# A change to a kernel

A Trainium2 kernel in raw Bass. Each change is traced through the code before it is run; then its result is given, and at the end why.

## The inputs

From the reference program:

~~~python
kernel_name = 'mk_gps_d1_gnn_r8_de25e9'
~~~

The reference program's inputs, by name, type and shape:

~~~text
x: float32 [2500, 256]
src: int32 [80000]
dst: int32 [80000]
L0_gnn_W_l: float32 [256, 256]
L0_gnn_W_r: float32 [256, 256]
L0_gnn_att: float32 [4, 64]
L0_gnn_bias: float32 [256]
L0_gnn_gamma: float32 [256]
L0_gnn_beta: float32 [256]
L0_mix_W_qk: float32 [2, 256, 256]
L0_mix_b_qk: float32 [2, 256]
L0_mix_W_v: float32 [256, 256]
L0_mix_b_v: float32 [256]
L0_mix_gamma: float32 [256]
L0_mix_beta: float32 [256]
L0_ffn_gate_w: float32 [256, 8]
L0_ffn_gate_b: float32 [8]
L0_ffn_w1: float32 [8, 256, 1024]
L0_ffn_b1: float32 [8, 1024]
L0_ffn_w2: float32 [8, 1024, 256]
L0_ffn_b2: float32 [8, 256]
~~~

## The kernel

This version passes the check below. Parts that the changes do not touch are left out, as marked.

~~~python
from contextlib import ExitStack
import concourse.bass as bass
from concourse import mybir
F32 = mybir.dt.float32
BF16 = mybir.dt.bfloat16
I32 = mybir.dt.int32
I16 = mybir.dt.int16
U32 = mybir.dt.uint32
ALU = mybir.AluOpType
ACT = mybir.ActivationFunctionType
AX = mybir.AxisListType
P = 128
NODES, DIM = 2500, 256
HEADS, HEAD = 4, 64
EDGES = 80000
TILES = -(-NODES // P)
# ... lines 17 to 20 left out
PASSES = -(-NODES // SPAN)
SUBS = GROUPS + PASSES
G = 4
QUADS = SUBS // G
RUN = 8
SUBS_RUN = RUN * G
RUNS = QUADS // RUN
RING = 2 * RUN
TURNS = QUADS // RING
CHUNKS = -(-SUBS // P)
SUBS_PAD = CHUNKS * P
QUAD_EDGES = G * P
ROW = DIM + HEADS
ROW3 = 3 * DIM
# ... lines 35 to 39 left out
assert GROUPS * P == EDGES and QUADS * G == SUBS and RUNS * RUN == QUADS and TURNS * RING == QUADS
BIG = 1e30
EXPERTS, FF = 8, 1024
CAP = -(-5 * NODES // (4 * EXPERTS))
FCH = FF // P
CT = -(-CAP // 4)
CTS = [CT, CT, CT, CAP - 3 * CT]
# ... lines 47 to 53 stand in the diff
def settle(eng, m):
    eng.sem_inc(m.met, 1)
class Chain:
    def __init__(self, eng, sem, base):
        self.eng, self.sem, self.base, self.n = eng, sem, base, 0
    def step(self, ins, settled=None):
# ... lines 60 to 62 left out
        if settled:
            settle(self.eng, settled)
# ... lines 65 to 68 left out
def sem_set(nc, ctx, prefix, names):
    sems = {}
    for name in names.split():
        if name[-1] == "*":
            sems[name[:-1]] = [semaphore(nc, ctx, f"{prefix}_{name[:-1]}{i}") for i in range(2)]
        else:
            sems[name] = semaphore(nc, ctx, f"{prefix}_{name}")
    return sems
def semaphore(nc, ctx, name):
    if isinstance(ctx, list):
        ctx.append(nc.alloc_semaphore(name=name))
        return ctx[-1]
    return ctx.enter_context(nc.semaphore(name))
# ... lines 82 to 85 left out
def memory(nc, ctx):
    m = Memory()
    def sb(name, shape, dt=F32):
        return ctx.enter_context(nc.sbuf_tensor(name, shape, dt))
    def dram(name, shape, dt=F32):
        return nc.dram_tensor(name, shape, dt, kind="Internal").ap()
# ... lines 92 to 107 left out
    m.links = sb("links", [1, 4, SUBS_PAD], BF16)
    m.keep = sb("keep_cols", [P, QUADS])
    m.final = sb("final_rows", [P, TILES], I32)
    m.bank = [ctx.enter_context(nc.psum_tensor(f"bank{i}", [P, 512], F32)) for i in range(8)]
# ... lines 112 to 116 left out
    m.constants = ctx.enter_context(nc.semaphore("constants"))
    m.prepared = ctx.enter_context(nc.semaphore("prepared"))
    m.weights_in = [ctx.enter_context(nc.semaphore(f"weights_in{q}")) for q in range(2)]
    m.met = ctx.enter_context(nc.semaphore("met"))
    m.loaded = [ctx.enter_context(nc.semaphore(f"att_loaded{r}")) for r in range(4)]
    m.gathered = [ctx.enter_context(nc.semaphore(f"att_gathered{r}")) for r in range(RING)]
    m.shifted = ctx.enter_context(nc.semaphore("lam_shifted"))
    m.d_xl = dram("d_xl", (PAD, ROW))
    m.d_xr = dram("d_xr", (PAD, ROW3), BF16)
# ... lines 126 to 132 stand in the diff
        return ctx.enter_context(nc.sbuf_tensor(name, shape, dt))
# ... lines 134 to 141 stand in the diff
    m.key_max = sb("lambda_key_max", [P, DIM])[:, :]
    m.drow = sb("e_drow", [P, 4, QUAD_EDGES], BF16)
    m.xr = sb("e_xr", [P, 4, ROW3], BF16)
    m.used = [0, 0]
def ring_view(m, half, partitions, *shape, dt=F32):
# ... lines 147 to 149 left out
    at = m.used[half]
    m.used[half] += n
    assert m.used[half] <= EARLY * G * ROW
    flat = m.ring[:, half * EARLY * G:(half + 1) * EARLY * G, :].rearrange("p n c -> p (n c)")
    view = flat[0:partitions, at:at + n]
# ... lines 155 to 162 stand in the diff
    m.w1 = sb("w1_rows", [P, 2, 2, FF])
    m.w2 = sb("w2_rows", [P, 2, FCH, DIM])
    m.b1 = sb("b1_cols", [P, 2, FCH])
    m.b2 = sb("b2_cols", [P, 2, 2])
def rstd_pool(pool, out, var, halves):
    return pool.tensor_tensor(out, var, halves, ALU.pow)
def survey(nc, ctx, m, a):
    sb = lambda name, shape, dt=F32: ctx.enter_context(nc.sbuf_tensor(name, shape, dt))
    s = sem_set(nc, m.front, "sur", "ends att blank ones ident tri ids iotas later zeros half var rstd xn aug chain "
# ... lines 172 to 180 stand in the diff
    eids = sb("p_eids", [P, EXPERTS], I32)
    att_raw = sb("p_att_raw", [P, DIM])
    att_lin = sb("p_att_lin", [P, DIM])
    wa = sb("p_wa", [P, 2, DIM])
# ... lines 185 to 201 left out
    passed = sb("n_passed", [PASSES, 2, SUBS_PAD], BF16)
# ... lines 203 to 230 left out
    links = sb("n_links", [P, 4, CHUNKS])
    links_t = sb("n_links_t", [4 * CHUNKS, P], BF16)
# ... lines 233 to 238 left out
    st = sb("a_st", [P, 2, 4, 6])
    mv = sb("a_mv", [P, TILES, 2])
    ve = sb("a_ve", [P, TILES])
    rs = sb("a_rs", [P, TILES])
# ... lines 243 to 249 stand in the diff
    ps_rk = [m.bank[0], m.bank[1], m.bank[2], m.bank[3]]
    ps_ends = [m.bank[4], m.bank[5]]
    ps_turn = [m.bank[4], m.bank[5]]
    ps_walk = m.bank[6][:, 256:256 + 3 * CHUNKS].rearrange("p (c k) -> p c k", k=3)
# ... lines 254 to 262 left out
    def by_sub(column):
        return column.unsqueeze(2).to_broadcast([P, CHUNKS, P])
    with nc.Block() as block:
        @block.sync
        def _(sp):
# ... lines 268 to 282 left out
            sp.wait_ge(s["blank"], 1)
# ... lines 284 to 286 left out
            for h in range(2):
                for i, vec in ((3, a.b_qk[1, :]), (0, a.mix_gamma), (1, a.mix_beta), (2, a.b_qk[0, :])):
                    sp.dma_start(m.cols[:, h, i:i + 1], vec[h * P:h * P + P].unsqueeze(1)).then_inc(m.constants, 16)
            sp.dma_start(m.bk_row[:, :], a.b_qk[1, :].unsqueeze(0)).then_inc(m.constants, 16)
            sp.dma_start(m.bv[:, :], a.b_v.partition_broadcast(P)).then_inc(m.constants, 16)
            for t, vec in ((m.bias, a.bias), (m.gamma, a.gamma), (m.beta, a.beta)):
                sp.dma_start(t[:, :], vec.partition_broadcast(P)).then_inc(m.constants, 16)
            for h in range(2):
                sp.dma_start(m.gate_w[:, h, :], a.gate_w[h * P:h * P + P, :]).then_inc(m.constants, 16)
# ... lines 296 to 315 stand in the diff
                if n == 14:
                    sp.wait_ge(s["tables"], 2)
                    sp.dma_start(m.d_rows.rearrange("(c p) e -> p c e", p=P), rows[:, :, :]).then_inc(s["stored"], 16)
            sp.wait_ge(s["tables"], 3)
            sp.dma_start(m.links[0:1, :, :].rearrange("o k (c p) -> o (k c) p", p=P), links_t[:, :]).then_inc(s["stored"], 16)
            sp.wait_ge(s["base"], 1)
            for r in range(4):
                sp.wait_ge(stored_r[r], 16)
            sp.wait_ge(s["stored"], 32)
            settle(sp, m)
            for k in range(4):
# ... lines 327 to 337 stand in the diff
                cols = slice(4 * b, 4 * b + 4)
                pool.wait_ge(s["var"], b + 1)
                rstd_pool(pool, rs[:, cols], ve[:, cols], neghalf[:, :]).then_inc(s["rstd"], 1)
            def edges_of(table, out, chunks, landed):
                for c in chunks:
                    pool.indirect_dma_start(out[:, c, :], None, table.rearrange("(g e) -> g e", e=P),
                                            bass.IndirectOffsetOnAxis(ap=row_of[:, c:c + 1], axis=0)).then_inc(landed, 16)
            def first_rows():
                pool.wait_ge(s["taken"], 2)
                for r in range(4):
                    pool.wait_ge(stored_l[r], 16 * FOURS)
                settle(pool, m)
                for i in range(EARLY * G):
                    pool.indirect_dma_start(m.ring[:, i, :], None, m.d_xl, bass.IndirectOffsetOnAxis(
                        ap=m.idx[:, i:i + 1], axis=0)).then_inc(m.gathered[i // G], 16)
            pool.memset(m.ones[:, :], 1.0).then_inc(s["ones"], 1)
            pool.memset(m.ident[:, :], 0.0).then_inc(s["ones"], 1)
            pool.memset(m.x[:, TILES - 1, :], 0.0).then_inc(s["blank"], 1)
# ... lines 356 to 369 left out
            pool.memset(m.keep[:, :], 1.0).then_inc(s["zeros"], 1)
# ... lines 371 to 375 left out
            pool.memset(held[:, :, :], 0.0).then_inc(s["zeros"], 1)
            pool.memset(join[:, :], 0.0).then_inc(s["zeros"], 1)
            roots(1)
            pool.wait_ge(s["places"], 1)
            edges_of(a.src, src_i, range(0, 3), s["fetched"])
            roots(2)
            edges_of(a.src, src_i, range(3, CHUNKS), s["fetched"])
            edges_of(a.dst, dst_i, range(0, 2), s["gathered"])
            roots(3)
            edges_of(a.dst, dst_i, range(2, CHUNKS), s["gathered"])
            roots(4)
# ... lines 387 to 393 stand in the diff
            ch = Chain(dve, s["chain"], 0)
            def variances(b):
                tiles = range(4 * b, 4 * b + 4)
                dve.wait_ge(fill[b], 16 if b < FOURS - 1 else 32)
                for n in tiles:
                    dve.bn_stats(st[:, b % 2, n % 4, :], m.x[:, n, :]).then_inc(s["norm"], 1)
                for n in tiles:
                    dve.wait_ge(s["norm"], 8 * b + n % 4 + 1)
                    dve.bn_aggr(mv[:, n, :], st[:, b % 2, n % 4, :]).then_inc(s["norm"], 1)
                dve.wait_ge(s["norm"], 8 * b + 8)
                dve.tensor_scalar(ve[:, 4 * b:4 * b + 4], mv[:, 4 * b:4 * b + 4, 1], LN_EPS, None, ALU.add).then_inc(s["var"], 1)
            def normals(b):
                dve.wait_ge(s["rstd"], b + 1)
                for n in range(4 * b, 4 * b + 4):
                    dve.tensor_scalar(m.xn[:, n, 0:DIM], m.x[:, n, :], mv[:, n, 0:1], rs[:, n:n + 1],
                                      ALU.subtract, ALU.mult).then_inc(s["xn"], 1)
            def remainder(n):
# ... lines 411 to 420 stand in the diff
                dve.wait_ge(s["keys"], n + 1)
                if n == 0:
                    dve.tensor_copy(m.key_max[:, :], m.keys[:, 0, :]).then_inc(s["peak"], 1)
# ... lines 424 to 426 left out
            def passes():
                dve.wait_ge(s["iotas"], 3)
                dve.tensor_copy(number[:, :], number_i[:, :]).then_inc(s["chain"], 1)
                dve.tensor_scalar(limit[:, :], number_i[:, :], float(SPAN), None, ALU.mult).then_inc(s["chain"], 1)
                dve.tensor_scalar(hit[:, :, :], turn_i[:, :, :], 0.0, None, ALU.is_equal).then_inc(s["chain"], 1)
                dve.tensor_copy(m.lane[:, :], ids[:, 0:1, 0]).then_inc(s["chain"], 1)
                dve.wait_ge(s["ends"], 16)
                dve.tensor_copy(ends[:, :], ends_i[:, :]).then_inc(s["chain"], 1)
                dve.wait_ge(s["chain"], 4)
                dve.tensor_reduce(turn[:, :], hit[:, :, :], AX.X, ALU.add).then_inc(s["chain"], 1)
                dve.tensor_scalar(quadrant[:, :], m.lane[:, :], float(SPAN), None, ALU.is_ge).then_inc(s["chain"], 1)
                dve.wait_ge(s["chain"], 7)
                dve.tensor_copy(lanes[:, :, :], turn[:, :].unsqueeze(2).to_broadcast([PASSES, G, SPAN])).then_inc(s["chain"], 1)
                dve.tensor_copy(pair[:, 1:2], turn[:, 0:1]).then_inc(s["pair"], 1)
                ch.n = 8
            def score_weights():
                dve.wait_ge(s["att"], 16)
                dve.tensor_scalar(att_lin[:, :], att_raw[:, :], 0.2, None, ALU.mult).then_inc(s["scaled"], 1)
                dve.wait_ge(weights[0], 32)
                dve.wait_ge(s["scaled"], 1)
                for h in range(2):
                    dve.tensor_tensor(wa[:, h, :], w_l[:, h, 0:DIM], att_lin[:, :], ALU.mult).then_inc(s["wa"], 1)
                for h in range(2):
                    dve.wait_ge(s["wa"], h + 1)
                    dve.tensor_reduce(w_l[:, h, DIM:ROW], wa[:, h, :].rearrange("p (h c) -> p h c", h=HEADS), AX.X, ALU.add).then_inc(s["aug"], 1)
            def first_subs():
                dve.wait_ge(s["endsps"], 1)
# ... lines 454 to 463 left out
                dve.tensor_scalar(passed[:, 0, :], sub_i[:, :], first_at[:, 0:1], None, ALU.is_ge).then_inc(s["passed"], 1)
                dve.tensor_scalar(passed[:, 1, :], quad_i[:, :], first_at[:, 0:1], None, ALU.is_ge).then_inc(s["passed"], 1)
            def places():
                dve.wait_ge(s["walkps"], 1)
# ... lines 468 to 470 left out
                dve.tensor_scalar(row_of[:, :], place[:, :], float(GROUPS - 1), None, ALU.min).then_inc(s["places"], 1)
            def held_lanes():
                dve.wait_ge(s["walkps"], 2)
                dve.tensor_scalar(m.base[:, :], ps_base, float(LAST_BASE), None, ALU.min).then_inc(s["base"], 1)
                ch.step(dve.tensor_copy(held_at[:, :], ps_held))
                dve.wait_ge(s["zeros"], 1)
                dve.tensor_tensor(m.keep[:, 1:QUADS], held_at[:, 1:QUADS], held_at[:, 0:QUADS - 1], ALU.is_equal)
                ch.step(dve.tensor_scalar(upto[:, :], tile_i[:, :], quadrant[:, 0:1], None, ALU.add))
            def count_quads(b):
                for n in range(4 * b, 4 * b + 4):
                    if n >= 4:
                        dve.wait_ge(s["wa"], 2 + n - 3)
                    dve.tensor_scalar(junk2[:, n % 4, :], held_at[:, :], upto[:, n:n + 1], 0.0, ALU.is_le, ALU.add,
                                      accum_out=times[:, n:n + 1]).then_inc(s["wa"], 1)
            def final_rows():
                dve.tensor_scalar(own[:, :], m.lane[:, 0:1].to_broadcast([P, TILES]), float(-P), None, ALU.add).then_inc(s["wa"], 1)
                dve.wait_ge(s["wa"], 2 + TILES + 1)
                dve.scalar_tensor_tensor(out=m.final[:, :], in0=times[:, :], scalar=float(P), in1=own[:, :],
                                         op0=ALU.mult, op1=ALU.add)
                dve.tensor_scalar(start[:, 0, :], walk[:, 0, :], float(SPAN), None, ALU.mult).then_inc(s["chain"], 1)
                dve.tensor_scalar(start[:, 1, :], walk[:, 2, :], float(LAST_BASE), float(SPAN), ALU.min, ALU.mult).then_inc(s["chain"], 1)
                dve.tensor_scalar(start[:, 2, :], walk[:, 1, :], float(-P), 1.0, ALU.mult, ALU.add).then_inc(s["chain"], 1)
                ch.n += 3
            def fixed_rows():
# ... lines 495 to 498 left out
                dve.tensor_copy(m.tile_ids[:, :, :], ids[:, :, :]).then_inc(s["fixed"], 1)
                dve.tensor_scalar(up[:, :], diag_i[:, :], 1.0, None, ALU.is_equal).then_inc(s["shifts"], 1)
                dve.tensor_scalar(up_first[:, :], diag_i[:, :], float(1 - P), None, ALU.is_equal).then_inc(s["shifts"], 1)
                dve.tensor_scalar(down[:, :], diag_i[:, :], -1.0, None, ALU.is_equal).then_inc(s["shifts"], 1)
                dve.tensor_scalar(down_last[:, :], diag_i[:, :], float(P - 1), None, ALU.is_equal).then_inc(s["shifts"], 1)
                dve.tensor_scalar(inner[:, :], end_i[:, :], 0.0, None, ALU.not_equal).then_inc(s["fixed"], 1)
                dve.wait_ge(s["fixed"], 2)
                dve.tensor_reduce(inner1[:, :], inner[:, :], AX.X, ALU.min).then_inc(s["fixed"], 1)
# ... lines 507 to 512 left out
                dve.tensor_copy(held[:, 0, 1:CHUNKS + 1], dst[:, :, P - 1]).then_inc(s["links"], 1)
                dve.tensor_copy(held[:, 1, 1:CHUNKS + 1], walk[:, 0, :]).then_inc(s["links"], 1)
            def source_rows():
                dve.wait_ge(s["fetched"], 16 * CHUNKS)
                dve.tensor_copy(src[:, :, :], src_i[:, :, :]).then_inc(s["turned"], 1)
            def span_offsets():
                dve.tensor_tensor(rel[:, :, :], dst[:, :, :], by_sub(start[:, 0, :]), ALU.subtract).then_inc(s["chain"], 1)
                dve.tensor_tensor(cyc[:, :, :], dst[:, :, :], by_sub(start[:, 2, :]), ALU.add).then_inc(s["chain"], 1)
# ... lines 521 to 529 left out
                dve.tensor_tensor(cyc[:, :, :], cyc[:, :, :], inside[:, :, :], ALU.mult).then_inc(s["turned"], 1)
                dve.tensor_tensor(rel[:, :, :], dst[:, :, :], by_sub(start[:, 1, :]), ALU.subtract).then_inc(s["chain"], 1)
# ... lines 532 to 534 left out
                dve.tensor_scalar(rel16[:, :, :], rel[:, :, :], -1.0, float(P), ALU.max, ALU.min).then_inc(s["tables"], 1)
                dve.wait_ge(s["zeros"], 4)
                dve.tensor_tensor(rows[:, :, 1:P], dst[:, :, 1:P], dst[:, :, 0:P - 1], ALU.not_equal).then_inc(s["chain"], 1)
# ... lines 538 to 540 left out
                dve.tensor_tensor(single[:, :], dst[:, :, 0], dst[:, :, P - 1], ALU.is_equal).then_inc(s["chain"], 1)
                dve.tensor_tensor(same[:, 0, :], ps_shift[:, 0, :], dst[:, :, 0], ALU.is_equal).then_inc(s["chain"], 1)
                dve.tensor_tensor(same[:, 1, :], ps_shift[:, 1, :], walk[:, 0, :], ALU.is_equal).then_inc(s["chain"], 1)
                ch.n += 3
                dve.wait_ge(s["chain"], ch.n)
                dve.tensor_tensor(join[:, 0:CHUNKS], same[:, 0, :], same[:, 1, :], ALU.mult).then_inc(s["links"], 1)
                dve.tensor_scalar(rows[:, :, 1:P], rows[:, :, 1:P], -BIG, None, ALU.mult).then_inc(s["chain"], 1)
# ... lines 548 to 556 left out
                dve.tensor_copy(m.idx[:, 0:half], ps_turn[0][:, :]).then_inc(s["taken"], 1)
                dve.tensor_copy(m.idx[:, half:SUBS_PAD], ps_turn[1][:, 0:SUBS_PAD - half]).then_inc(s["taken"], 1)
# ... lines 559 to 562 left out
                dve.tensor_tensor(links[:, 0, :], single[:, :], join[:, 0:CHUNKS], ALU.mult).then_inc(s["chain"], 1)
                dve.tensor_copy(links[:, 1, :], join[:, 0:CHUNKS]).then_inc(s["chain"], 1)
                ch.n += 2
                ch.step(dve.tensor_scalar(goes_on[:, :], ps_next, inner1[:, 0:1], None, ALU.mult))
                dve.tensor_tensor(links[:, 2, :], single[:, :], goes_on[:, :], ALU.mult).then_inc(s["chain"], 1)
                dve.tensor_copy(links[:, 3, :], goes_on[:, :]).then_inc(s["chain"], 1)
                ch.n += 2
                dve.wait_ge(s["chain"], ch.n)
                dve.tensor_scalar(links[:, :, :], links[:, :, :], -1.0, BIG, ALU.add, ALU.mult).then_inc(s["links"], 1)
# ... lines 572 to 576 left out
                dve.tensor_copy(links_t[:, :], ps_links).then_inc(s["tables"], 1)
# ... lines 578 to 639 left out
        def _(pe):
# ... lines 641 to 656 left out
            def shifts():
# ... lines 658 to 668 left out
            def turn_lanes():
                pe.wait_ge(s["turned"], 2)
                pe.wait_ge(s["taken"], 2)
                for c in range(CHUNKS):
                    last = pe.transpose(ps_turn[c // 4][:, c % 4 * P:c % 4 * P + P], cyc[:, c, :], m.ident[:, :])
                last.then_inc(s["turnps"], 1)
            def next_joins():
                pe.wait_ge(s["links"], 3)
                pe.matmul(ps_next, down[:, :], join[:, 0:CHUNKS], start=True, stop=False)
                pe.matmul(ps_next, down_last[:, :], join[:, 1:CHUNKS + 1], start=False, stop=True).then_inc(s["shiftps"], 1)
            def turn_links():
                pe.wait_ge(s["links"], 4)
                pe.transpose(ps_links, links[:, :, :].rearrange("p k c -> p (k c)"), m.ident[:, :]).then_inc(s["linksps"], 1)
# ... lines 682 to 695 left out
            def right_product(n):
# ... lines 697 to 699 left out
                if n >= 4:
                    pe.wait_ge(s["rest"], n - 3)
# ... lines 702 to 732 left out
            for n in range(TILES):
                right_product(n)
                if n == 6:
                    shifts()
# ... lines 737 to 744 left out
        def _(act):
            def rows_turned(n):
                act.wait_ge(s["xtps"], n + 1)
                act.copy(m.xnt[:, n, :], ps_x[n % 2][:, 0:DIM]).then_inc(s["xt"], 1)
# ... lines 749 to 760 stand in the diff
                    act.wait_ge(stored_l[n % 4], n // 4 * 16)
                act.copy(xl[:, n % 4, :], ps_l[n % 2][:, 0:ROW]).then_inc(s["xl"], 1)
                act.wait_ge(s["xl"], n + 1)
                settle(act, m)
# ... lines 765 to 776 left out
WEIGH_LAG = RUN + 3
CLOSE_LAG = WEIGH_LAG + 1
SPREAD_LAG = WEIGH_LAG - 1
STORE_LAG = CLOSE_LAG + 4
SHARED = QUADS - WEIGH_LAG
class Quad:
    def __init__(self, turn, slot):
        self.turn, self.slot = turn + slot // RING, slot % RING
        self.k = self.turn * RING + self.slot
        self.at = self.slot % RUN
        self.run = self.turn * 2 + self.slot // RUN
    def ago(self, n):
        return Quad(self.turn, self.slot - n)
    def of(self, n):
        return self.turn * (RING // n) + self.slot // n
    def known(self):
        return isinstance(self.k, int)
    def since(self, first):
        return not self.known() or self.k >= first
    def exists(self):
        return not self.known() or 0 <= self.k < QUADS
def over_quads(eng, body, behind=0):
    for slot in range(RING):
        body(Quad(0, slot))
    with eng.Fori(1, TURNS - 1) as turn:
        for slot in range(RING):
            body(Quad(turn, slot))
    for slot in range(RING + behind):
        body(Quad(TURNS - 1, slot))
# ... lines 806 to 812 stand in the diff
    xl = m.ring
    drow, xr = m.drow, m.xr
    sel = sb("e_sel", [P, 2, QUAD_EDGES], BF16)
    edge = sb("e_edge", [P, 2, G, DIM])
# ... lines 817 to 838 left out
    lam = sb("l_lam", [P, 2, DIM])
# ... lines 840 to 851 left out
    FOURS = TILES // 4
# ... lines 853 to 866 left out
    with nc.Block() as block:
        @block.sync
        def _(sp):
            def load(q):
                r = q.slot % 4
                if q.since(4):
                    sp.wait_ge(s["sel"], q.k - 3)
                    sp.wait_ge(s["edges"], q.k - 3)
                    settle(sp, m)
                base = sp.value_load(m.base[0:1, bass.ds(q.k, 1)], min_val=0, max_val=LAST_BASE)
                sp.dma_start(drow[:, r, :], m.d_rel[bass.ds(q.k * G, G), :].rearrange("g e -> (g e)").partition_broadcast(P)).then_inc(loaded[r], 16)
                sp.dma_start(xr[:, r, :], m.d_xr[bass.ds(base * SPAN, P), :]).then_inc(loaded[r], 16)
            def load_rows(q):
                p = q.slot // RUN
                if q.since(2 * RUN):
                    sp.wait_ge(s["tops"], q.run - 1)
                    settle(sp, m)
                subs = bass.ds(q.run * SUBS_RUN, SUBS_RUN)
                sp.dma_start(rows[:, p, :], m.d_rows[subs, :].unsqueeze(0).to_broadcast([HEADS, SUBS_RUN, ROWS])).then_inc(s["rows"][p], 16)
            def store(q):
                r = q.slot % 4
                sp.wait_ge(s["acc"], q.k + 1)
                settle(sp, m)
                sp.dma_start(m.d_hist[bass.ds(q.k * P, P), :], flat(acc[:, r, :, :])).then_inc(stored[r], 16)
            def reload(b):
                tiles = slice(4 * b, min(4 * b + 4, TILES - 1))
                if b == 0:
                    sp.wait_ge(sl["ctxps"], 1)
# ... lines 895 to 911 stand in the diff
        def _(pool):
            def quad(q):
                p = q.slot // RUN
                if q.at == 0 and not q.known():
                    pool.wait_ge(s["idx"], q.run - 1)
                if q.known() and q.k < EARLY:
                    return
                if q.since(RING):
                    pool.wait_ge(s["prod"], q.k - RING + 1)
                settle(pool, m)
                for g in range(G):
                    at = q.at * G + g
                    column = m.idx[:, q.k * G + g:q.k * G + g + 1] if q.known() else idx[p][:, at:at + 1]
                    pool.indirect_dma_start(xl[:, q.slot * G + g, :], None, m.d_xl, bass.IndirectOffsetOnAxis(
                        ap=column, axis=0)).then_inc(gathered[q.slot], 16)
                if q.known() and q.k == RING - 1:
                    pool.wait_ge(sl["var"], 2)
                    rstd_pool(pool, rs[:, :], ve[:, :], neghalf[:, :]).then_inc(sl["rstd"], 1)
            over_quads(pool, quad)
            pool.wait_ge(sl["mix"], 2)
            pool.tensor_tensor(m.b_mix[:, :], m.b_mix[:, :], m.beta[:, :], ALU.add).then_inc(sl["rowed"], 1)
            pool.wait_ge(sl["rowed"], 1)
            pool.wait_ge(sl["x"], 16 * (FOURS + 1))
            for b in range(FOURS):
                four = m.x[:, 4 * b:4 * b + 4, :]
                pool.tensor_tensor(four, four, m.b_mix[:, :].unsqueeze(1).to_broadcast([P, 4, DIM]), ALU.add)
        @block.vector
        def _(dve):
            dve.tensor_copy(att_relu, m.att_relu[:, :]).then_inc(s["fixed"], 1)
            dve.tensor_copy(lane_up, m.lane_up[:, :]).then_inc(s["fixed"], 1)
# ... lines 942 to 945 left out
            dve.memset(neghalf[:, :], -0.5).then_inc(sl["var"], 1)
            dve.wait_ge(s["init"], 4)
            dve.wait_ge(s["fixed"], 2)
            lamed = Chain(dve, sl["chain"], 0)
            def keys_less(b):
# ... lines 951 to 953 left out
                less = dve.tensor_tensor(keys, keys, ps_shift.unsqueeze(1).to_broadcast([P, 4, DIM]), ALU.add)
                if b < FOURS - 1:
                    less.then_inc(sl["less"], 1)
                else:
                    lamed.step(less)
                    dve.tensor_scalar(m.keys[:, TILES - 1, :], m.keys[:, TILES - 1, :], 0.0, None, ALU.min).then_inc(sl["less"], 1)
            def lambda_rows():
# ... lines 961 to 966 stand in the diff
                    lamed.step(dve.bn_stats(st[:, half, :], lam[:, half, :]), settled=m)
                    lamed.step(dve.bn_aggr(mv[:, half, :], st[:, half, :]))
                dve.tensor_scalar(ve[:, :], mv[:, :, 1], LN_EPS, None, ALU.add).then_inc(sl["var"], 1)
            def lambda_normal():
                dve.wait_ge(sl["rstd"], 1)
                lamed.step(dve.tensor_tensor(sc[:, :], rs[:, :], m.cols[:, :, 0], ALU.mult))
                for half in range(2):
                    lamed.step(dve.tensor_scalar(lam[:, half, :], lam[:, half, :], mv[:, half, 0:1], sc[:, half:half + 1],
                                                 ALU.subtract, ALU.mult))
                    dve.tensor_scalar(lam[:, half, :], lam[:, half, :], m.cols[:, half, 1:2], None, ALU.add).then_inc(sl["bn"], 1)
            def select(q):
                r, b = q.slot % 4, q.slot % 2
                dve.wait_ge(loaded[r], (q.of(4) + 1) * 32)
                if q.since(2):
                    dve.wait_ge(s["edges"], q.k - 1)
                dve.tensor_scalar(sel[:, b, :], drow[:, r, :], m.lane[:, 0:1], None, ALU.is_equal).then_inc(s["sel"], 1)
            def sum_edges(q):
                b = q.slot % 2
                dve.wait_ge(s["edges"], q.k + 1)
                dve.wait_ge(gathered[q.slot], (q.turn + 1) * 64)
                if q.since(2):
# ... lines 988 to 1004 left out
            def spread(q):
                b = q.slot % 2
                if q.since(2):
                    dve.wait_ge(s["agg"], q.k - 1)
                dve.tensor_tensor(selt[:, b, :, :], lane_up.unsqueeze(1).to_broadcast([P, G, P]),
                                  m.cyclic[:, bass.ds(q.k * G, G)].unsqueeze(2).to_broadcast([P, G, P]),
                                  ALU.is_equal).then_inc(s["selt"], 1)
            def add_sums(q):
# ... lines 1013 to 1019 left out
                if q.since(4):
                    dve.wait_ge(stored[r], q.of(4) * 16)
                dve.scalar_tensor_tensor(out=flat(acc[:, r, :, :]), in0=flat(before), scalar=m.keep[:, bass.ds(q.k, 1)],
                                         in1=ps_agg[q.slot % 2], op0=ALU.mult, op1=ALU.add).then_inc(s["acc"], 1)
            def share_weights(q):
                b = q.slot % 2
                dve.wait_ge(s["ex"], q.k + 1)
                dve.tensor_tensor(prod[:, b, 2:4, :, 0:HEAD], xl[:, q.slot * G + 2:q.slot * G + 4, 0:DIM].rearrange("p g (h c) -> p g h c", h=HEADS),
                                  prod[:, b, 2:4, :, HEAD:HCOLS].to_broadcast([P, 2, HEADS, HEAD]), ALU.mult).then_inc(s["shares"], 1)
            def linear(o):
                p = o.slot // RUN
                dve.wait_ge(s["score"], o.k + RUN)
                dve.tensor_tensor(score[:, p, :, :], score[:, p, :, :],
                                  xl[:, p * SUBS_RUN:(p + 1) * SUBS_RUN, DIM:ROW].rearrange("p i h -> p h i"), ALU.add).then_inc(s["lin"], 1)
            def scan_on(o):
                p = o.slot // RUN
                dve.wait_ge(s["turned"], o.run + 1)
                dve.wait_ge(s["rows"][p], (o.turn + 1) * 16)
                dve.tensor_tensor_scan(run[:, :], rows[:, p, 0:P], ps_turn, -BIG, ALU.add, ALU.max).then_inc(s["run"], 1)
            def scan_back(o):
                p = o.slot // RUN
                dve.wait_ge(s["run"], o.run + 1)
                dve.tensor_tensor_scan(top[:, back], rows[:, p, 1:PEN][:, back], run[:, back], -BIG, ALU.add, ALU.max).then_inc(s["top"], 1)
            def take_ends(o):
                p = o.slot // RUN
                dve.wait_ge(s["ends"], o.run + 1)
                dve.tensor_copy(heads[:, :, 1:SUBS_RUN + 1], ps_ends[:, 0:P].rearrange("p (h i) -> p h i", h=HEADS)).then_inc(s["heads"], 1)
                dve.tensor_copy(heads[:, :, 0:1], fwd[:, 1 - p, :, SUBS_RUN:SUBS_RUN + 1]).then_inc(s["heads"], 1)
            def chain_on(o):
                p = o.slot // RUN
                dve.wait_ge(s["heads"], 2 * o.run + 2)
                dve.wait_ge(s["links"], 2 * o.run + 2)
                dve.tensor_tensor_scan(flat(fwd[:, p, :, :]), flat(fwd_link[:, :, :]), flat(heads[:, :, :]), -BIG,
                                       ALU.add, ALU.max).then_inc(s["fwd"], 1)
                dve.tensor_tensor_scan(bwd[:, 0:P][:, back], flat(bwd_link[:, :, :])[:, back], ps_ends[:, P:2 * P][:, back], -BIG,
                                       ALU.add, ALU.max).then_inc(s["bwd"], 1)
# ... lines 1056 to 1061 left out
            def first_gap(o):
                dve.wait_ge(s["carried"], 2 * o.run + 2)
                dve.tensor_tensor(drop[:, :], carried[:, 0, :, 0], bwd[:, 0:P:SUBS_RUN], ALU.subtract).then_inc(s["drop"], 1)
# ... lines 1065 to 1074 left out
            def raise_more(o):
                p = o.slot // RUN
# ... lines 1077 to 1079 left out
            def less_tops(o):
                p = o.slot // RUN
                dve.wait_ge(s["topped"], o.run + 1)
                dve.tensor_tensor(flat(diff[:, p, :, :]), flat(score[:, p, :, :]), ps_turn, ALU.subtract).then_inc(s["diff"], 1)
# ... lines 1084 to 1086 left out
            def rescale(o):
                dve.wait_ge(s["fac"], o.run + 1)
                if o.since(1):
                    dve.wait_ge(s["acc"], o.k)
                dve.scalar_tensor_tensor(out=old[:, :, :], in0=ps_fac.unsqueeze(2).to_broadcast([P, HEADS, HCOLS]), scalar=1.0,
                                         in1=acc[:, 3, :, :], op0=ALU.add, op1=ALU.mult).then_inc(s["old"], 1)
            def quad(q):
                live = q.exists()
                o = q.ago(RUN + q.at)
                closing = o.exists() and q.since(RUN)
# ... lines 1097 to 1110 stand in the diff
                    select(q.ago(-2))
                if at == 2:
# ... lines 1113 to 1134 stand in the diff
                if at == 2:
# ... lines 1136 to 1141 stand in the diff
                    lambda_rows()
                if q.known() and q.k == CLOSE_LAG:
                    lambda_normal()
            for k in range(2):
# ... lines 1146 to 1148 left out
        def _(pe):
            def contexts(b):
# ... lines 1151 to 1154 left out
                if b == FOURS - 1:
                    last.then_inc(sl["ctxps"], 1)
            def query_weights():
                pe.wait_ge(sl["less"], FOURS)
                for half in range(2):
                    for inn in range(2):
                        last = pe.transpose(ps_wide[:, half * DIM + inn * P:half * DIM + inn * P + P],
                                            m.w_q[:, inn, half * P:half * P + P], m.ident[:, :])
                last.then_inc(sl["wqps"], 1)
            def turn_contexts():
                pe.wait_ge(sl["ctx"], 2)
                pe.wait_ge(sl["wq"], 1)
# ... lines 1167 to 1170 left out
                last.then_inc(sl["turnedps"], 1)
            def lambda_rows():
                pe.wait_ge(sl["turned"], 1)
# ... lines 1174 to 1177 left out
                last.then_inc(sl["lamps"], 1)
            def mix_weights():
                pe.wait_ge(sl["bn"], 2)
# ... lines 1181 to 1185 left out
                last.then_inc(sl["mixps"], 1)
            def mix_row():
                pe.wait_ge(sl["mix"], 1)
                for half in range(2):
                    last = pe.matmul(ps_wide[:, 0:DIM], m.cols[:, half, 2:3].to_broadcast([P, P]), lam[:, half, :], start=(half == 0), stop=(half == 1))
                last.then_inc(sl["mixps"], 1)
            def edges(q):
                r, b = q.slot % 4, q.slot % 2
                pe.wait_ge(loaded[r], (q.of(4) + 1) * 32)
# ... lines 1195 to 1198 left out
                for g in (2, 3, 0, 1):
# ... lines 1200 to 1203 left out
                    if g < 2:
                        if g == 0:
                            pe.wait_ge(gathered[q.slot], (q.turn + 1) * 64)
                        last = pe.matmul(out, m.ident[:, :], xl[:, q.slot * G + g, 0:DIM], start=False, stop=True)
                last.then_inc(s["edges"], 1)
            def turn_scores(o):
# ... lines 1210 to 1214 left out
                if o.known() and o.k == 0:
                    pe.wait_ge(sl["turned"], 1)
                pe.transpose(ps_turn, flat(score[:, p, :, :]), m.ident[:, :]).then_inc(s["turned"], 1)
            def take_ends(o):
                pe.wait_ge(s["top"], o.run + 1)
                if o.since(RUN):
                    pe.wait_ge(s["old"], o.run)
                pe.transpose(ps_ends[:, 0:P], top[:, P - 1:P], m.ident[:, :])
                pe.transpose(ps_ends[:, P:2 * P], top[:, 0:1], m.ident[:, :]).then_inc(s["ends"], 1)
# ... lines 1224 to 1251 left out
            def quad(q):
                o = q.ago(RUN + q.at)
                at = q.at if o.exists() and q.since(RUN) else None
# ... lines 1255 to 1286 left out
        def _(act):
# ... lines 1288 to 1308 left out
            def links(o):
# ... lines 1310 to 1343 left out
def node_update(nc, ctx, m, a):
    sb = lambda name, shape, dt=F32: ctx.enter_context(nc.sbuf_tensor(name, shape, dt))
    s = sem_set(nc, m.sems, "upd", "init row den share out neg_part low_e mixps hid joined stats1 aggr1 var1 rstd1 turned x1 stats2 aggr2 var2 rstd2 shift norm normps normt logits gex gexed oh posps gate_chain packed placed kept scattered")
    fetched = [m.sems.enter_context(nc.semaphore(f"upd_fetched{b}")) for b in range(TILES // 4)]
    bias, gamma, gate_w, gate_b = m.bias, m.gamma, m.gate_w, m.gate_b
    FOURS = TILES // 4
# ... lines 1350 to 1372 left out
    which = sb("u_which", [P, TILES])
    hot = sb("u_hot", [P, TILES, EXPERTS])
    before = sb("u_before", [P, TILES + 1, EXPERTS])
# ... lines 1376 to 1378 left out
    at = sb("u_at", [P, TILES])
# ... lines 1380 to 1388 left out
    def mix(n):
        return ps_mix[n // 4 % 2][n % 4 // 2][:, n % 2 * DIM:n % 2 * DIM + DIM]
    with nc.Block() as block:
# ... lines 1392 to 1474 left out
        def _(dve):
# ... lines 1476 to 1505 left out
            def places(b):
# ... lines 1507 to 1569 left out
            def shifts(b):
# ... lines 1571 to 1641 left out
def experts(nc, ctx, m, a):
    sb = lambda name, shape, dt=F32: ctx.enter_context(nc.sbuf_tensor(name, shape, dt))
# ... lines 1644 to 1659 left out
    with nc.Block() as block:
        @block.sync
        def _(sp):
            def load_rows(e):
                if e >= 4:
                    sp.wait_ge(s["out"], (e - 3) * 2)
                for j in range(4):
                    lo = e * CAP + j * CT
# ... lines 1668 to 1742 left out
        def _(act):
            def keep_rows(e):
                for half in range(2):
                    act.wait_ge(s["rowst"], e * 2 + 1 + half)
                    act.copy(rowst[:, e % 2, half, :], m.bank[half][:, 0:CAP]).then_inc(s["rowsb"], 1)
# ... lines 1748 to 1762 left out
        def _(dve):
            def tokens(e):
                q = e % 2
                dve.wait_ge(landed[e % 4], (e // 4 + 1) * 64)
                if e >= 2:
                    dve.wait_ge(s["stored"][q], e // 2 * 64)
# ... lines 1769 to 1773 left out
            def results(e, i):
# ... lines 1775 to 1779 left out
                dve.tensor_tensor(one, m.bank[6 + i][0:CT, :].rearrange("p (j c) -> p j c", j=2),
                                  rows[e % 4][0:CT, two, DIM + 1:DIM + 2].to_broadcast([CT, 2, DIM]), ALU.mult).then_inc(s["shared"], 1)
# ... lines 1782 to 1792 left out
                if e >= 2:
                    dve.wait_ge(s["stored"][q], e // 2 * 64)
                dve.tensor_tensor(out[0:CT, q, two, :], one, rows[e % 4][0:CT, two, HEAD_COLS:PACK], ALU.add).then_inc(s["out"], 1)
            dve.wait_ge(s["blank"], 4)
# ... lines 1797 to 1806 left out
def graph_block(nc, x, src, dst, W_l, W_r, att, bias, gamma, beta, W_qk, b_qk, W_v, b_v, mix_gamma, mix_beta,
# ... lines 1808 to 1812 left out
    a.gate_w, a.gate_b, a.w1, a.b1, a.w2, a.b2 = gate_w, gate_b, w1, b1, w2, b2
    with ExitStack() as whole:
        m = memory(nc, whole)
        m.sems = whole
# ... lines 1817 to 1823 stand in the diff
            nc.all_engine_barrier()
            with ExitStack() as buffers:
                attend(nc, buffers, m, a)
        with ExitStack() as back:
            back_memory(nc, back, m)
            for stage in (node_update, experts):
                with ExitStack() as buffers:
                    stage(nc, buffers, m, a)
def kernel(**inputs):
# ... lines 1833 to 1838 left out
    for name in _INS:
        a = _np.ascontiguousarray(inputs[name])
        arrays[f"in_{name}_dram"] = a
        args.append(nc.dram_tensor(f"in_{name}_dram", a.shape, _mybir.dt.from_np(a.dtype), kind="ExternalInput").ap())
    args.append(nc.dram_tensor("out_0_dram", (NODES, DIM), F32, kind="ExternalOutput").ap())
# ... lines 1844 to 1846 left out
~~~

## The check

Each version is built for the chip and then run in the instruction-level simulator with its race detector on. The run must end, and the outputs must be finite and agree with the reference within bounds. A version can fail by a data race, a semaphore race, a deadlock, NaN or inf, wrong values, a read of memory that it has not written, or a refusal by the build. The simulator fills memory that was never written with NaN and refuses most reads of bytes that still belong to an earlier tile.

## Change 1, to the kernel above

~~~diff
--- before.py
+++ after.py
@@ -47,7 +47,8 @@
 TRASH = EXPERTS * CAP
 HEAD_COLS = DIM + 4
 PACK = HEAD_COLS + DIM
-ZERO_ROWS = 4
+BLANKS = 2 * (TURNS - 2)
+BLANK = -(-(TRASH + 1) // (2 * BLANKS)) * 2
 EARLY = RING // 2
 LN_EPS = 1e-5
 CONSTANTS = 20 * 16
@@ -126,7 +127,7 @@
     m.d_rel = dram("d_rel", (SUBS_PAD, P), BF16)
     m.d_rows = dram("d_rows", (SUBS_PAD, ROWS))
     m.d_hist = dram("d_hist", (QUADS * P, ACC))
-    m.d_in = dram("d_in", (TRASH + ZERO_ROWS, PACK))
+    m.d_in = dram("d_in", (BLANK * BLANKS, PACK))
     return m
 def shared_memory(nc, ctx, m):
     def sb(name, shape, dt=F32):
@@ -134,8 +135,10 @@
     m.ring = sb("gathered_rows", [P, RING * G, ROW])
     m.cols = sb("lambda_cols", [P, 2, 4])
     m.keys = m.x
-    m.w_q = sb("lambda_w_q", [P, 2, DIM])[:, :, :]
-    m.w_v = sb("lambda_w_v", [P, 2, DIM])[:, :, :]
+    lambda_w = sb("lambda_w", [P, 4, DIM])
+    m.w_q = lambda_w[:, 0:2, :]
+    m.w_v = lambda_w[:, 2:4, :]
+    m.blank = lambda_w[:, :, :].rearrange("p k d -> p (k d)")[0:BLANK // 2, 0:PACK]
     m.ctxt = sb("lambda_ctxt", [P, 2, DIM + 1])[:, :, :]
     m.bv = sb("lambda_bv", [P, DIM])[:, :]
     m.bk_row = sb("lambda_bk_row", [1, DIM])[:, :]
@@ -155,8 +158,6 @@
     if dt == I32:
         view = view.bitcast(I32)
     return view if len(shape) == 1 else view.rearrange("p (a b) -> p a b", a=shape[0])
-def front_memory(nc, ctx, m):
-    m.zero = ctx.enter_context(nc.sbuf_tensor("zero", [P, ZERO_ROWS, PACK], F32))
 def back_memory(nc, ctx, m):
     def sb(name, shape, dt=F32):
         return ctx.enter_context(nc.sbuf_tensor(name, shape, dt))
@@ -172,9 +173,10 @@
                 "wa scaled norm fixed endsps passed walkps places shifts gathered fetched links shiftps turned turnps taken linksps tables stored "
                 "xtps xt right left hi keys rest mid xr xl peak base pair maxps peaks top topps bottom")
     FOURS = TILES // 4
+    RIGHTS = 8
     fill = [semaphore(nc, m.front, f"sur_fill{b}") for b in range(FOURS)]
     weights = [semaphore(nc, m.front, f"sur_weights{k}") for k in range(2)]
-    stored_r = [semaphore(nc, m.front, f"sur_stored_r{r}") for r in range(4)]
+    stored_r = [semaphore(nc, m.front, f"sur_stored_r{r}") for r in range(RIGHTS)]
     stored_l = [semaphore(nc, m.front, f"sur_stored_l{r}") for r in range(4)]
     lane = sb("p_lane", [P, P], I32)
     ids = sb("p_ids", [P, TILES, 2], I32)
@@ -243,7 +245,7 @@
     neghalf = sb("a_neghalf", [P, 4])
     rest = sb("a_rest", [P, 2, DIM])
     xl = sb("a_xl", [P, 4, ROW])
-    xr3 = sb("a_xr3", [P, 4, ROW3], BF16)
+    xr3 = sb("a_xr3", [P, RIGHTS, ROW3], BF16)
     mx = sb("l_mx", [P, 2])
     ps_x = [m.bank[0], m.bank[1]]
     ps_l = [m.bank[2], m.bank[3]]
@@ -296,20 +298,10 @@
                 sp.dma_start(m.w_q[:, h, :], a.W_qk[0, h * P:h * P + P, :]).then_inc(m.constants, 16)
                 sp.dma_start(m.w_v[:, h, :], a.W_v[h * P:h * P + P, :]).then_inc(m.constants, 16)
             sp.dma_start(m.gate_b[:, :], a.gate_b.partition_broadcast(P)).then_inc(m.constants, 16)
-            blank = TRASH + ZERO_ROWS
-            m.zero_stored = 16 * -(-blank // (P * ZERO_ROWS))
-            def blank_slots(lo):
-                n = min(P * ZERO_ROWS, blank - lo) // ZERO_ROWS
-                sp.dma_start(m.d_in[lo:lo + n * ZERO_ROWS, :].rearrange("(p r) c -> p r c", r=ZERO_ROWS),
-                             m.zero[0:n, :, :]).then_inc(m.prepared, 16)
             for n in range(TILES):
                 sp.wait_ge(s["xr"], n + 1)
                 settle(sp, m)
-                sp.dma_start(m.d_xr[n * P:n * P + P, :], xr3[:, n % 4, :]).then_inc(stored_r[n % 4], 16)
-                if n == 6:
-                    sp.wait_ge(s["zeros"], 5)
-                if n >= 6 and n % 2 == 0 and (n - 6) * 2 * P < blank:
-                    blank_slots((n - 6) * 2 * P)
+                sp.dma_start(m.d_xr[n * P:n * P + P, :], xr3[:, n % RIGHTS, :]).then_inc(stored_r[n % RIGHTS], 16)
                 if n == 8:
                     sp.wait_ge(s["tables"], 1)
                     sp.dma_start(m.d_rel.rearrange("(c p) e -> p c e", p=P), rel16[:, :, :]).then_inc(s["stored"], 16)
@@ -327,11 +319,11 @@
                 base = sp.value_load(m.base[0:1, k:k + 1], min_val=0, max_val=LAST_BASE)
                 sp.dma_start(m.drow[:, k, :], m.d_rel[k * G:k * G + G, :].rearrange("g e -> (g e)").partition_broadcast(P)).then_inc(m.loaded[k], 16)
                 sp.dma_start(m.xr[:, k, :], m.d_xr[bass.ds(base * SPAN, P), :]).then_inc(m.loaded[k], 16)
+            for r in range(RIGHTS):
+                sp.wait_ge(stored_r[r], 16 * len(range(r, TILES, RIGHTS)))
             for r in range(4):
-                sp.wait_ge(stored_r[r], 16 * FOURS)
                 sp.wait_ge(stored_l[r], 16 * FOURS)
             sp.wait_ge(s["stored"], 48)
-            sp.wait_ge(m.prepared, m.zero_stored)
         @block.gpsimd
         def _(pool):
             def roots(b):
@@ -387,7 +379,6 @@
             pool.memset(rows[:, :, 0:PEN], 0.0).then_inc(s["zeros"], 1)
             pool.affine_select(out=m.tri[:, :], in_=m.ones[:, :], compare_op=ALU.is_ge, fill=0.0, base=0,
                                pattern=[[1, P]], channel_multiplier=-1).then_inc(s["tri"], 1)
-            pool.memset(m.zero[:, :, :], 0.0).then_inc(s["zeros"], 1)
             first_rows()
         @block.vector
         def _(dve):
@@ -411,10 +402,10 @@
                 dve.wait_ge(s["hi"], n + 1)
                 if n >= 2:
                     dve.wait_ge(s["xr"], n - 1)
-                dve.tensor_tensor(rest[:, n % 2, :], ps_rk[n % 4][:, 0:DIM], xr3[:, n % 4, 0:DIM], ALU.subtract).then_inc(s["rest"], 1)
+                dve.tensor_tensor(rest[:, n % 2, :], ps_rk[n % 4][:, 0:DIM], xr3[:, n % RIGHTS, 0:DIM], ALU.subtract).then_inc(s["rest"], 1)
             def last_part(n):
                 dve.wait_ge(s["mid"], n + 1)
-                dve.tensor_tensor(xr3[:, n % 4, 2 * DIM:3 * DIM], rest[:, n % 2, :], xr3[:, n % 4, DIM:2 * DIM],
+                dve.tensor_tensor(xr3[:, n % RIGHTS, 2 * DIM:3 * DIM], rest[:, n % 2, :], xr3[:, n % RIGHTS, DIM:2 * DIM],
                                   ALU.subtract).then_inc(s["xr"], 1)
             def peak(n):
                 valid = LAST if n == TILES - 1 else P
@@ -749,12 +740,12 @@
             def right_part(n):
                 act.wait_ge(s["right"], n + 1)
                 act.copy(m.keys[:, n, :], ps_rk[n % 4][:, DIM:2 * DIM]).then_inc(s["keys"], 1)
-                if n >= 4:
-                    act.wait_ge(stored_r[n % 4], n // 4 * 16)
-                act.copy(xr3[:, n % 4, 0:DIM], ps_rk[n % 4][:, 0:DIM]).then_inc(s["hi"], 1)
+                if n >= RIGHTS:
+                    act.wait_ge(stored_r[n % RIGHTS], n // RIGHTS * 16)
+                act.copy(xr3[:, n % RIGHTS, 0:DIM], ps_rk[n % 4][:, 0:DIM]).then_inc(s["hi"], 1)
             def middle_part(n):
                 act.wait_ge(s["rest"], n + 1)
-                act.copy(xr3[:, n % 4, DIM:2 * DIM], rest[:, n % 2, :]).then_inc(s["mid"], 1)
+                act.copy(xr3[:, n % RIGHTS, DIM:2 * DIM], rest[:, n % 2, :]).then_inc(s["mid"], 1)
             def left_part(n):
                 act.wait_ge(s["left"], n + 1)
                 if n >= 4:
@@ -806,7 +797,7 @@
 def attend(nc, ctx, m, a):
     sb = lambda name, shape, dt=F32: ctx.enter_context(nc.sbuf_tensor(name, shape, dt))
     s = sem_set(nc, m.sems, "att", "init idx sel edges summed relu score lin turned run top ends heads fwd bwd carried drop cols raised tops topped diff rr f fac ex prod selt agg old acc rows* links fixed shares")
-    sl = sem_set(nc, m.sems, "lam", "chain less e ctxps ctx wqps wq turnedps turned lamps lam var rstd bn mixps mix rowed x")
+    sl = sem_set(nc, m.sems, "lam", "chain less e ctxps ctx wqps wq turnedps turned lamps lam var rstd bn mixps mix rowed x clear")
     loaded, gathered = m.loaded, m.gathered
     stored = [m.sems.enter_context(nc.semaphore(f"att_stored{r}")) for r in range(4)]
     idx = [sb(f"e_idx{q}", [P, SUBS_RUN], I32) for q in range(2)]
@@ -895,17 +886,25 @@
                 sp.dma_start(m.x[:, tiles, :], a.x[tiles.start * P:tiles.stop * P, :].rearrange("(t p) c -> p t c", p=P)).then_inc(sl["x"], 16)
                 if b == FOURS - 1:
                     sp.dma_start(m.x[0:LAST, TILES - 1, :], a.x[(TILES - 1) * P:NODES, :]).then_inc(sl["x"], 16)
+            def blank_slots(q):
+                sp.wait_ge(sl["clear"], 1)
+                settle(sp, m)
+                sp.dma_start(m.d_in[bass.ds((q.of(RUN) - 2) * BLANK, BLANK), :].rearrange("(p r) c -> p r c", r=2),
+                             m.blank.unsqueeze(1).to_broadcast([BLANK // 2, 2, PACK])).then_inc(m.prepared, 16)
             def quad(q):
                 if q.exists():
                     if q.since(4):
                         load(q)
                     if q.at == 0:
                         load_rows(q)
+                if not q.known() and q.at == 4:
+                    blank_slots(q)
                 if q.known() and QUADS <= q.k < QUADS + FOURS:
                     reload(q.k - QUADS)
                 if q.since(STORE_LAG):
                     store(q.ago(STORE_LAG))
             over_quads(sp, quad, behind=STORE_LAG)
+            sp.wait_ge(m.prepared, 16 * BLANKS)
             for r in range(4):
                 sp.wait_ge(stored[r], 16 * (QUADS // 4))
         @block.gpsimd
@@ -961,6 +960,7 @@
                 dve.wait_ge(sl["ctx"], 2)
                 lamed.step(dve.reciprocal(rz[:, :], ctxt[:, :, DIM]))
                 dve.wait_ge(sl["lamps"], 1)
+                dve.memset(m.blank, 0.0).then_inc(sl["clear"], 1)
                 for half in range(2):
                     lamed.step(dve.scalar_tensor_tensor(out=lam[:, half, :], in0=ps_lam[:, half * DIM:half * DIM + DIM],
                                                         scalar=rz[:, half:half + 1], in1=m.bv, op0=ALU.mult, op1=ALU.add))
@@ -1097,14 +1097,10 @@
                 at = q.at if closing else None
                 if at == 0:
                     linear(o)
-                if at == 1:
-                    take_ends(o)
                 if at == 3:
                     factor(o)
                 if live:
                     sum_edges(q)
-                if at == 1:
-                    chain_on(o)
                 if at == 2:
                     raise_tops(o)
                 if not q.known() or q.k + 2 < QUADS:
@@ -1113,22 +1109,22 @@
                     raise_more(o)
                 if live:
                     relus(q)
-                if at == 0:
-                    scan_on(o)
                 if at == 1:
+                    take_ends(o)
+                    chain_on(o)
                     carry(o)
                 if at == 4:
                     rescale(o)
                 v = q.ago(WEIGH_LAG)
                 if v.known() and SHARED <= v.k < QUADS:
                     share_weights(v)
+                w = q.ago(SPREAD_LAG)
+                if at == 4 and q.since(SPREAD_LAG) and w.exists():
+                    spread(w)
                 if q.since(CLOSE_LAG):
                     add_sums(q.ago(CLOSE_LAG))
-                w = q.ago(SPREAD_LAG)
-                if q.since(SPREAD_LAG) and w.exists():
+                if at != 4 and q.since(SPREAD_LAG) and w.exists():
                     spread(w)
-                if at == 0:
-                    scan_back(o)
                 if at == 1:
                     first_gap(o)
                     first_drop(o)
@@ -1136,6 +1132,9 @@
                     less_tops(o)
                 if live:
                     scores(q)
+                if at == 0:
+                    scan_on(o)
+                    scan_back(o)
                 if q.known() and q.k < FOURS:
                     keys_less(q.k)
                 if q.known() and q.k == RUN:
@@ -1817,7 +1816,6 @@
         with ExitStack() as front:
             shared_memory(nc, front, m)
             with ExitStack() as buffers:
-                front_memory(nc, buffers, m)
                 m.front = []
                 survey(nc, buffers, m, a)
             nc.clear_and_free_semaphores(m.front)
~~~

### Trace

1. The diff, hunk by hunk.
   - Constants: `ZERO_ROWS` goes; `BLANKS` and `BLANK` come.
   - `memory`: the `m.d_in` shape.
   - `shared_memory`: `w_q` and `w_v` become slices of one `lambda_w`; `m.blank` is a view over it.
   - `front_memory` and `m.zero` are removed, with the call.
   - `survey`: `RIGHTS = 8`; `stored_r` has 8 semaphores; `xr3` has 8 slots.
   - `survey` sync: the blank stores and the `zeros` 5 wait go; the final waits are rewritten.
   - `survey` gpsimd: the fifth `zeros` memset goes.
   - `survey` vector and scalar: `% 4` becomes `% RIGHTS` on `xr3` and `stored_r`.
   - `attend`: new semaphore `clear`; sync gains `blank_slots` and a wait on `m.prepared`; DVE gains a memset in `lambda_rows`.
   - DVE `quad`: `take_ends`, `chain_on`, `scan_on`, `scan_back` and, at `at == 4`, `spread` move.

2. Constants. GROUPS is 80000/128 = 625. `SUBS` must divide into 64s; SPAN 32 gives PASSES 79, SUBS 704, QUADS 176, TURNS 11 and RUNS 22, which meets the assertions. TILES is 20, FOURS 5, CAP 391, TRASH 3128, PACK 516. `BLANKS` = 2*9 = 18. `BLANK` = ceil(3129/36)*2 = 87*2 = 174. `m.d_in` has 174*18 = 3132 rows, equal to the old 3128+4. The trash row 3128 lies inside.

3. `m.blank`. The flattened `lambda_w` row has 1024 floats; on its 87 partitions `[0:87, 0:516]` covers all of `w_q` and the first four columns of `w_v`. The DMA source `to_broadcast([87, 2, 516])` has a zero step on a source only, and the Trainium skill's DMA page says a source may repeat. The destination `(p r) c -> p r c` names 174 distinct rows once. Partitions come from dim 0 on the SBUF side.

4. Does every row get zeroed exactly once? `not q.known() and q.at == 4` holds only in `Fori(1, TURNS - 1)`, turns 1 to 9, slots 4 and 12. `q.of(RUN) - 2` is turn*2 + slot//8 - 2: the first trip gives 0 and 1, turn 5 gives 8 and 9, turn 9 gives 16 and 17. The last range is 2958 to 3132. There are 18 stores, 288 increments, and the wait is `16 * BLANKS` = 288. Only the total is waited for, so sharing the semaphore among stores in flight is harmless. Whether left-out lines use `m.zero_stored` is not visible.

5. Is the zeroing of `m.blank` ordered with the weight readers? The memset follows `dve.wait_ge(sl["lamps"], 1)`. `lamps` comes from the last matmul of PE `lambda_rows`, which waits for `turned`; that follows `turn_contexts`, which waits for `wq`, which follows the transposes of `m.w_q` in `query_weights`. Matmuls complete in program order, so those reads are finished. The place where the turned `w_q` is copied, and the lines of `mix_weights`, are left out; no printed line reads `m.w_q` or `m.w_v` after `lamps`. The DMA waits `clear` >= 1 before it reads.

6. Can the `clear` wait hang? `lambda_rows` runs on DVE at k = 8. SP first waits at k = 20, after `load(20)` waited `sel` >= 17. DVE at k = 8 needs only loads through k = 10, issued long before. No cycle.

7. `zeros`: the printed increments are keep, held, join, rows, and then the removed fifth. The remaining printed waits are 1 and 4, reached by the first four. Closed.

8. `xr3` with eight slots. For n = 8, ACT waits `stored_r[0]` >= 16, tile 0's store; for n = 19, `stored_r[3]` >= 32, tiles 3 and 11. DVE and ACT index the same slot by `n % RIGHTS`, ordered by `hi`, `rest`, `mid`, `xr`. A store on one semaphore is issued only after the previous one landed, so no wait is ambiguous. The final waits are 48 for r 0 to 3 and 32 for r 4 to 7, matching tiles {0,8,16} and {4,12}.

9. The unchanged `sp.wait_ge(stored_r[r], 16)` for r in 0..3 guards the first four `m.d_xr` loads. Before, ACT's waits implied tiles 0 to 15 landed; now n = 8..15 imply tiles 0 to 7, and n = 16..19 tiles 8 to 11. Quads 0 to 3 cover at most 2048 edges, near 64 nodes on average if destinations are sorted, so the rows read lie in the first few tiles. The margin covers about 1536 rows. Closed for plausible data.

10. Space: `survey` loses 4*516*4 = 8256 bytes and gains 4*768*2 = 6144. `lambda_w` equals the two old tensors. `survey` adds four front semaphores, freed before `attend`; with those of `memory` its printed total is about 100, below the 256 on the core, of which some are reserved.

11. DVE at `at == 0`. `scan_on` and `scan_back` now follow `scores(q)`. `scan_back` already followed `add_sums` and `spread`, so the new predecessor of `top` is `scores(q)` alone. Would `scores` wait on PE work behind `take_ends`? It follows `sum_edges(q)`, which already needed `edges(q)`; the lines of `scores` are left out. `scan_back` waits `run`, so its read of the fresh `run` is ordered. For o.k = 0, PE waits for `sl["turned"]`, which does not depend on DVE `lambda_rows`.

12. DVE at `at == 1`. `take_ends` and `chain_on` now follow `sum_edges`, `select` and `relus`. `carry` already stood there, so nothing past `carry` is delayed in order. `chain_on` waits `heads` 2*run+2 and `links`. The next `take_ends` still reads `fwd[1-p]` long after its write. The PE transpose needs only `top` and `old`. No printed wait closes a cycle.

13. DVE at `at == 4`. With q = 20, `spread(10)` now precedes `add_sums(8)`. `spread(10)` waits `agg` >= 9, and `add_sums(8)` belongs to quad 8, the first of run 1, whose `agg` count is likewise 9. So no new wait is introduced. `rescale` still precedes both and writes `old` before `add_sums` uses it.

14. Could PE then overwrite `ps_agg[0]` for quad 10 while `add_sums(8)` reads it? Earlier, `selt` from `spread(10)` also implied `add_sums(8)` had been issued. Now it does not at `at == 4`, so a wait on `acc` in PE's aggregation is needed. Those lines are left out. The neighbouring printed resources each carry their own wait (`agg` for `selt`, `stored` for `acc`, `edges` for `sel`), so the ordering is open rather than disproved.

15. The end of `attend`: SP waits 288 on `m.prepared` before its block closes, so the zero stores land before the scatter of `node_update`, and before the buffers of `node_update` reuse `lambda_w`.

16. Weighing. Counts, coverage, aliasing and slot rotation agree. The riskiest new access is the memset over `w_q`, closed by `dve.wait_ge(sl["lamps"], 1)`. The remaining possible fault is a race on `ps_agg` from step 14, resting on unseen lines. The forecast is a pass.

Verdict before the run: it passes the check (chance of passing: 70 in 100).

### Result

The version failed with a semaphore race.

~~~text
SemaphoreRace: SP (I-159) waits for semaphore $160 sur_stored >= 32, which can be met by SP (I-135) (incremented it to 32) and also by SP (I-152) (incremented it to 48): on hardware the wait may pass after either.
~~~

## Trying a fix

SP waits for `stored` >= 32 (I-159), counting the `m.d_rel` store and the `m.d_rows` store of n == 14 (I-135). The `m.links` DMA (I-152) is issued before that wait and raises the count to 48. With four slots, ACT's wait for n = 19 was `stored_r[3]` >= 64, tile 15's store. Tile 15 follows `m.d_rows` on SP's queue, so its full completion, reached through `xr` 20, also put the `m.links` increment after the counted ones. With `RIGHTS = 8` that wait is 32, tiles 3 and 11, both issued before n == 14. Nothing now orders I-152. The wait for 32 must precede the `m.links` DMA; moving it there still guards the `m.d_rel` loads. The `stored_r` >= 16 waits are safe, because tile n + 8 waits for tile n.

~~~diff
--- before.py
+++ after.py
@@ -310,9 +310,10 @@
                     sp.dma_start(m.d_rows.rearrange("(c p) e -> p c e", p=P), rows[:, :, :]).then_inc(s["stored"], 16)
             sp.wait_ge(s["tables"], 3)
+            sp.wait_ge(s["stored"], 32)
+            settle(sp, m)
             sp.dma_start(m.links[0:1, :, :].rearrange("o k (c p) -> o (k c) p", p=P), links_t[:, :]).then_inc(s["stored"], 16)
             sp.wait_ge(s["base"], 1)
             for r in range(4):
                 sp.wait_ge(stored_r[r], 16)
-            sp.wait_ge(s["stored"], 32)
             settle(sp, m)
             for k in range(4):
~~~

When SP reaches the moved wait, only the stores that make 16 and 32 have been issued, so only both together can meet it. The third increment follows the wait, and the final wait for 48 counts all three. Both awaited stores are already issued, so no cycle arises. The extra `settle` only raises `met`. The open risk is a second fault in `attend`, such as the `ps_agg` ordering of step 14, which rests on left-out lines. A pass is likely. Chance of passing: 77 in 100.

The patched version passed the check.

The run confirms that the moved wait ends the race on `stored`; the patched version was not run on a chip. The patch removes the ambiguous wait and keeps all eight slots. It gives up the overlap of the `m.links` store with the `m.d_rows` store, an overlap that the four-slot version did not have either. The added `settle(sp, m)` was not tested alone. The `ps_agg` risk in the forecast rests on left-out lines, and the race detector reported nothing there.

## Why change 1 failed

The rule, from the message: a wait must not be meetable by different increments. An increment that the wait does not count, and that is large enough to meet it in place of a counted one, is safe only when it is ordered after the wait, or after the increments that the wait counted. The Trainium skill's DMA page gives the same hazard for two DMAs in flight on one semaphore.

Before the change the second kind of order protected these lines. The same page makes a semaphore increment land after every earlier write of that SDMA engine, and a 128-partition store spans all 16, so tile 15's full count also stood for `m.d_rows`. The patch supplies the first kind.

On hardware the wait may pass early, as the message says, but by the printed code that does no harm (not run on a chip): the loads after the wait need `d_rel`, which tile 17's wait for tile 9's store already covers, and the final wait of 48 needs all three.

The trace in hindsight. Step 8 went wrong by scope. It checked the waits on `stored_r` itself, "so no wait is ambiguous", and did not ask which waits on other semaphores rested on the four-slot rotation. No step visited `sp.wait_ge(s["stored"], 32)`, though step 9 had the deciding fact: before, "ACT's waits implied tiles 0 to 15 landed", and now only tiles 8 to 11 for `n = 16..19`. It applied this to `m.d_xr` alone. Setting `if n == 14:` beside tile 15, and counting three increments of 16 against a wait for 32, would have shown the fault.

Step 16's "slot rotation agree" was therefore too broad, and its sentence that the remaining possible fault was a race on `ps_agg` was false: the wait on `stored` remained as well. Step 13 states what `add_sums(8)` waits for from lines that are not printed. The possible `ps_agg` race of step 14 is no part of the message; the patch leaves that order unchanged, and the patched version passed the race detector.

To carry over. When a change deepens a buffer's rotation, list what the old slot-reuse waits also proved had landed on that DMA queue, and recheck each partial-count wait on a semaphore shared by several DMAs.
